# Placement of the output-projection weight prefetch in the sync engine's program over the last attention pairs

A Trainium2 kernel in raw Bass, reviewed for correctness before it was run.

## The reference

~~~python
import numpy as np
import jax
import jax.numpy as jnp
def _softmax(x, axis=-1):
    return jax.nn.softmax(x, axis=axis)
def _gelu(x):
    return jax.nn.gelu(x, approximate=True)
def _silu(x):
    return jax.nn.silu(x)
def _sigmoid(x):
    return jax.nn.sigmoid(x)
def _layernorm(x, axis=-1, eps=1e-05):
    m = jnp.mean(x, axis=axis, keepdims=True)
    v = jnp.var(x, axis=axis, keepdims=True)
    return (x - m) / jnp.sqrt(v + eps)
def _scatter_add(tgt, idx, src, axis=0):
    return tgt.at[idx].add(src)
def _segment_sum(src, seg, n):
    return jax.ops.segment_sum(src, seg, n)
kernel_name = 'mk_adaln_d1_jaxref_r4_9a39cb'
def setup_inputs(seed: int=0):
    np.random.seed(seed)
    _w = jnp.asarray
    def _L0_attn_setup():
        import jax, jax.numpy as jnp
        import numpy as np
        B, S, D = (2, 512, 1024)
        H = 32
        HD = D // H
        THETA = 10000.0
        def _rope_cos_sin(seq_len, head_dim, theta=THETA):
            inv = 1.0 / theta ** (np.arange(0, head_dim, 2)[:head_dim // 2].astype(np.float32) / head_dim)
            t = np.arange(seq_len)
            f = np.outer(t, inv).astype(np.float32)
            return (jnp.asarray(np.cos(f)), jnp.asarray(np.sin(f)))
        def _apply_rotary(x, cos, sin):
            xr = x.astype(jnp.float32).reshape(*x.shape[:-1], HD // 2, 2)
            x0, x1 = (xr[..., 0], xr[..., 1])
            c = cos[None, :, None, :]
            s = sin[None, :, None, :]
            o0 = x0 * c - x1 * s
            o1 = x0 * s + x1 * c
            return jnp.stack((o0, o1), axis=-1).reshape(*x.shape[:-1], HD)
        key = jax.random.key(seed)
        ks = jax.random.split(key, 5)
        std = 0.02
        return {'x': jax.random.normal(ks[0], (B, S, D), dtype=jnp.float32), 'wq': jax.random.normal(ks[1], (D, D), dtype=jnp.float32) * std, 'wk': jax.random.normal(ks[2], (D, D), dtype=jnp.float32) * std, 'wv': jax.random.normal(ks[3], (D, D), dtype=jnp.float32) * std, 'wo': jax.random.normal(ks[4], (D, D), dtype=jnp.float32) * std}
    _L0_attn_in = _L0_attn_setup()
    def _L0_ffn_setup():
        import jax, jax.numpy as jnp
        import numpy as np
        B, S, D, O, E, R = (4, 512, 1024, 1024, 8, 16)
        SCALING = 32.0 / 16.0
        MAX_THRESHOLD = 0.125
        key = jax.random.key(seed)
        ks = jax.random.split(key, 8)
        return {'x': jax.random.normal(ks[0], (B, S, D), jnp.float32), 'W_base': jax.random.normal(ks[1], (O, D), jnp.float32) * (1.0 / np.sqrt(D)), 'b_base': jax.random.normal(ks[2], (O,), jnp.float32) * 0.02, 'W_gate': jax.random.normal(ks[3], (E, D), jnp.float32) * (1.0 / np.sqrt(D)), 'W_thr': jax.random.normal(ks[4], (D,), jnp.float32) * (1.0 / np.sqrt(D)), 'b_thr': jax.random.normal(ks[5], (1,), jnp.float32) * 0.02, 'A_w': jax.random.normal(ks[6], (E, R, D), jnp.float32) * (1.0 / np.sqrt(D)), 'B_w': jax.random.normal(ks[7], (E, O, R), jnp.float32) * (1.0 / np.sqrt(R))}
    _L0_ffn_in = _L0_ffn_setup()
    _L0_c = _w((lambda *s: np.random.randn(*s).astype(np.float32) * 0.05)(2, 1024))
    _L0_wmod = _w((lambda *s: np.random.randn(*s).astype(np.float32) * 0.05)(1024, 6 * 1024) * 1024 ** (-0.5))
    _d = {'L0_attn_x': _L0_attn_in['x'], 'L0_attn_wq': _L0_attn_in['wq'], 'L0_attn_wk': _L0_attn_in['wk'], 'L0_attn_wv': _L0_attn_in['wv'], 'L0_attn_wo': _L0_attn_in['wo'], 'L0_ffn_W_base': _L0_ffn_in['W_base'], 'L0_ffn_b_base': _L0_ffn_in['b_base'], 'L0_ffn_W_gate': _L0_ffn_in['W_gate'], 'L0_ffn_W_thr': _L0_ffn_in['W_thr'], 'L0_ffn_b_thr': _L0_ffn_in['b_thr'], 'L0_ffn_A_w': _L0_ffn_in['A_w'], 'L0_ffn_B_w': _L0_ffn_in['B_w'], 'L0_c': _L0_c, 'L0_wmod': _L0_wmod}
    _x0 = _d['L0_attn_x']
    _d['L0_attn_x'] = jax.random.normal(jax.random.fold_in(jax.random.key(seed), 1), (2, 1024, 1024), dtype=_x0.dtype)
    del _x0
    return _d
def reference(L0_attn_x, L0_attn_wq, L0_attn_wk, L0_attn_wv, L0_attn_wo, L0_ffn_W_base, L0_ffn_b_base, L0_ffn_W_gate, L0_ffn_W_thr, L0_ffn_b_thr, L0_ffn_A_w, L0_ffn_B_w, L0_c, L0_wmod):
    def _L0_attn_ref(x, wq, wk, wv, wo):
        import jax, jax.numpy as jnp
        import numpy as np
        B, S, D = (2, 512, 1024)
        H = 32
        HD = D // H
        THETA = 10000.0
        def _rope_cos_sin(seq_len, head_dim, theta=THETA):
            inv = 1.0 / theta ** (np.arange(0, head_dim, 2)[:head_dim // 2].astype(np.float32) / head_dim)
            t = np.arange(seq_len)
            f = np.outer(t, inv).astype(np.float32)
            return (jnp.asarray(np.cos(f)), jnp.asarray(np.sin(f)))
        def _apply_rotary(x, cos, sin):
            xr = x.astype(jnp.float32).reshape(*x.shape[:-1], HD // 2, 2)
            x0, x1 = (xr[..., 0], xr[..., 1])
            c = cos[None, :, None, :]
            s = sin[None, :, None, :]
            o0 = x0 * c - x1 * s
            o1 = x0 * s + x1 * c
            return jnp.stack((o0, o1), axis=-1).reshape(*x.shape[:-1], HD)
        b, s, d = x.shape
        q = (x @ wq).reshape(b, s, H, HD)
        k = (x @ wk).reshape(b, s, H, HD)
        v = (x @ wv).reshape(b, s, H, HD)
        cos, sin = _rope_cos_sin(s, HD)
        q = _apply_rotary(q, cos, sin)
        k = _apply_rotary(k, cos, sin)
        scale = 1.0 / jnp.sqrt(jnp.float32(HD))
        scores = jnp.einsum('bqhd,bkhd->bhqk', q, k) * scale
        causal = jnp.tril(jnp.ones((s, s), dtype=bool))
        scores = jnp.where(causal[None, None], scores, jnp.finfo(scores.dtype).min)
        probs = jax.nn.softmax(scores, axis=-1)
        out = jnp.einsum('bhqk,bkhd->bqhd', probs, v).reshape(b, s, d)
        return out @ wo
    def _L0_ffn_ref(x, W_base, b_base, W_gate, W_thr, b_thr, A_w, B_w):
        import jax, jax.numpy as jnp
        import numpy as np
        B, S, D, O, E, R = (4, 512, 1024, 1024, 8, 16)
        SCALING = 32.0 / 16.0
        MAX_THRESHOLD = 0.125
        base = jnp.einsum('bsd,od->bso', x, W_base) + b_base
        xf = x.reshape(-1, D)
        gate = jax.nn.softmax(xf @ W_gate.T, axis=-1)
        thr = jax.nn.sigmoid(xf @ W_thr + b_thr[0]) * MAX_THRESHOLD
        adapted = gate - thr[:, None]
        selected = (adapted >= 0).astype(x.dtype)
        w = adapted * selected
        wsum = jnp.sum(w, axis=-1, keepdims=True)
        wsum = jnp.where(wsum == 0, jnp.ones_like(wsum), wsum)
        w = w / wsum
        h = jnp.einsum('nd,erd->ner', xf, A_w)
        moe = jnp.einsum('ner,ne,eor->no', h, w, B_w) * SCALING
        return base + moe.reshape(base.shape)
    x = L0_attn_x
    mod = (_silu(L0_c) @ L0_wmod).reshape(L0_c.shape[0], 6, 1, -1)
    sa, ca, ga, sb, cb, gb = (mod[:, 0], mod[:, 1], mod[:, 2], mod[:, 3], mod[:, 4], mod[:, 5])
    ga = (2 * (ga >= 0) - 1) * jnp.maximum(jnp.abs(ga), 0.25)
    gb = (2 * (gb >= 0) - 1) * jnp.maximum(jnp.abs(gb), 0.25)
    h = _layernorm(x, axis=-1) * (1 + ca) + sa
    x = x + ga * _L0_attn_ref(h, L0_attn_wq, L0_attn_wk, L0_attn_wv, L0_attn_wo)
    h = _layernorm(x, axis=-1) * (1 + cb) + sb
    x = x + gb * _L0_ffn_ref(h, L0_ffn_W_base, L0_ffn_b_base, L0_ffn_W_gate, L0_ffn_W_thr, L0_ffn_b_thr, L0_ffn_A_w, L0_ffn_B_w)
    return x
_drawn_inputs = setup_inputs
def setup_inputs(seed=0):
    import zlib
    import numpy as np
    out = dict(_drawn_inputs(seed))
    spreads = {}
    factors = {'L0_attn_wq': 8.0,
     'L0_attn_wk': 8.0,
     'L0_attn_wv': 5.878,
     'L0_attn_wo': 5.886,
     'L0_ffn_b_base': 38.988,
     'L0_ffn_W_thr': 4.677}
    for name, (base, spread) in spreads.items():
        noise = np.random.default_rng([zlib.crc32(name.encode()), seed]).standard_normal(out[name].shape)
        drawn = base * np.exp(spread * noise) if base else spread * noise
        out[name] = jnp.asarray(drawn.astype(out[name].dtype))
    for name, factor in factors.items():
        out[name] = (out[name] * factor).astype(out[name].dtype)
    return out
~~~

## The kernel before

This version deadlocked:

~~~text
DeadlockException: Deadlock detected!
simulate(): machine quiescent with 29 timeline(s) still parked — deadlock:
  core 0 I-14113: parked on SemWait { wait: SyncWait { sync_type: semaphore, id: 174, ant_name: Some("wo_ld0"), wait_mode: sem_ge_imm, wait_value: Some(16), wait_reg: None }, receive_overhead_ns: 4 }
  core 0 I-1450: parked on SemWait { wait: SyncWait { sync_type: semaphore, id: 167, ant_name: Some("at_ok"), wait_mode: sem_ge_imm, wait_value: Some(60), wait_reg: None }, receive_overhead_ns: 0 }
  core 0 I-18023: parked on SemWait { wait: SyncWait { sync_type: semaphore, id: 155, ant_name: Some("row_ok"), wait_mode: sem_ge_imm, wait_value: Some(753), wait_reg: None }, receive_overhead_ns: 11 }
  core 0 I-19687: parked on SemWait { wait: SyncWait { sync_type: semaphore, id: 177, ant_name: Some("wo_hi_ok"), wait_mode: sem_ge_imm, wait_value: Some(1), wait_reg: None }, receive_overhead_ns: 35 }
  core 0 I-19689: parked on DeviceAcquire { device: Engine { engine: Pool, component: WAIT_STAGE }, role: OTHER, parts: DeviceParts { mask: 65535, mode: 0 } }
  core 0 I-19691: parked on DeviceAcquire { device: Engine { engine: Pool, component: WAIT_STAGE }, role: OTHER, parts: DeviceParts { mask: 65535, mode: 0 } }
  core 0 I-19693: parked on DeviceAcquire { device: Engine { engine: Pool, component: WAIT_STAGE }, role: OTHER, parts: DeviceParts { mask: 65535, mode: 0 } }
[cut]
~~~

Parts that the change does not touch are left out, as marked.

~~~python
from contextlib import ExitStack
import concourse.bass as bass
from concourse import mybir
F32 = mybir.dt.float32
F32R = mybir.dt.float32r
BF16 = mybir.dt.bfloat16
ALU = mybir.AluOpType
ACT = mybir.ActivationFunctionType
AX_X = mybir.AxisListType.X
P = 128
B, S, D = 2, 1024, 1024
H, HD = 32, 32
GH = P // HD
G = H // GH
NT = S // P
KT = D // P
BANK = 512
E_, R_ = 8, 16
ER = E_ * R_
EPS = 1e-5
SCALING = 2.0
MAX_THRESHOLD = 0.125
LEAST = -3e38
MASKED = -1e30
SCALE = HD ** -0.5
AGW = ER + 10
MODC = 6 * D // BANK
FIRST_MOD = 2 * D // BANK
GATE_CHUNKS = [k for k in range(MODC) if k * BANK // D in (2, 5)]
T = B * G
PAIRS = 2 * T
HALF = HD // 2
TILES = [(c, kt) for c in range(2) for kt in range(4 * (c + 1))]
NU = len(TILES)
DIAGS = [i for i, (c, kt) in enumerate(TILES) if kt >= 4 * c]
ROWS = [(qt, part, h) for qt in range(NT) for part in range(qt // 4 + 1) for h in range(2)]
NR = len(ROWS)
EARLY_ROWS = sum(qt < 4 for qt, _, _ in ROWS)
ROW_SLOTS = {2: 3, 3: 3, 4: 2, 5: 3, 6: 3, 7: 2, 8: 3, 9: 3, 10: 2}
FIRST_ROW = {s: sum(n for q, n in ROW_SLOTS.items() if q < s) for s in ROW_SLOTS}
M0_SLOT = 8
assert sum(ROW_SLOTS.values()) == NR
NORM_STEPS = [("stats", 0), ("norm", 1), (("turn", 0), 3), (("scale", 0), 3), (("turn", 1), 4), (("split", 0), 4),
# ... lines 44 to 83 left out
LN_U = 2 * G - 2
NORM_AT = {}
# ... lines 86 to 88 left out
SPILL = range(2 * NU, max(NORM_AT) + 1)
# ... lines 90 to 104 left out
def ring_order():
    ring = [("tab", k) for k in range(4)]
    def before(b):
# ... lines 108 to 112 left out
        ring.append(("m", u0, 0))
    for u in range(PAIRS):
        if u % (2 * G) == 0:
            before(u // (2 * G))
# ... lines 117 to 126 left out
RING = ring_order()
PLACE = {u: i for i, u in enumerate(RING)}
assert len(PLACE) == len(RING)
def adaln_block(nc, x_in, wq, wk, wv, wo, W_base, b_base, W_gate, W_thr, b_thr, A_w, B_w, c_in, wmod,
                rope_c, ident_c, mask_c, sel_c, out):
    attn_dram = nc.dram_tensor("attn_scratch", [D, B * S], F32, kind="Internal").ap()
    mod_dram = nc.dram_tensor("mod_scratch", [B, 6 * D], F32, kind="Internal").ap()
# ... lines 134 to 136 left out
    with outer:
        def sem(name):
            return outer.enter_context(nc.semaphore(name))
        def keep(name, shape, dt):
            return outer.enter_context(nc.sbuf_tensor(name, shape, dt))
        def psum(name, cols):
            return outer.enter_context(nc.psum_tensor(name, [P, cols], F32))
# ... lines 144 to 158 left out
        wm_more = start.enter_context(nc.sbuf_tensor("wm_more", [P, 2, KT, BANK], F32))
        x_start = start.enter_context(nc.sbuf_tensor("x_start", [P, 2, D], F32))
        h_start = start.enter_context(nc.sbuf_tensor("h_start", [P, 2, BANK], F32))
        start.enter_context(nc.sbuf_tensor("gap_start", [P, 2, BANK], F32))
        wm_one = start.enter_context(nc.sbuf_tensor("wm_one", [P, KT, BANK], F32))
        start.close()
        phase_a = ExitStack()
        def sb(name, shape, dt):
            return phase_a.enter_context(nc.sbuf_tensor(name, shape, dt))
# ... lines 168 to 215 left out
        def sb2(name, shape, dt):
            return phase_b.enter_context(nc.sbuf_tensor(name, shape, dt))
# ... lines 218 to 274 left out
        w_ld = [sem(f"w_ld{j}") for j in range(3)]
        qk_hi_ok = sem("qk_hi_ok")
        qk_lo_ok = sem("qk_lo_ok")
        v_hi_ok = sem("v_hi_ok")
        v_lo_ok = sem("v_lo_ok")
        proj_mm = sem("proj_mm")
        rope_mul = sem("rope_mul")
# ... lines 282 to 346 left out
        STACKING = 12 * 16
# ... lines 348 to 356 left out
        UNITS = unit
        GATE_STEPS = 8
# ... lines 359 to 404 left out
        def load_early(sp):
            for c in range(2):
                stacked_all(sp, PAIRS - 1, c)
            sp.wait_ge(proj_mm, 6 * T)
            for i in range(len(stage)):
# ... lines 410 to 413 left out
        def phase_b_sync(sp):
# ... lines 415 to 420 left out
            sp.wait_ge(a_lo_ok, 1)
            sp.wait_ge(at_ok, 2 * PAIRS)
            load_a(sp, 1)
            for b in range(B):
# ... lines 425 to 428 left out
            load_x(1, 1)
            for x in range(2 * PAIRS - 2, 2 * PAIRS):
                chunk_stored(sp, x)
            sp.wait_ge(st_lo, UNITS)
# ... lines 433 to 449 left out
        def phase_b_tensor(pe):
            pe.wait_ge(mcol2_ld, 32)
            pe.wait_ge(pv_ev, 2 * PAIRS)
            pe.transpose(ps_pv[:, 0:4 * KT], mcol_rows[:, :], ident[0:4 * KT, 0:4 * KT]).then_inc(mcol2_t, 1)
            def turn_weights(part):
                for n, i, kind, k, half, bank in turned(part):
                    if n == 0:
                        pe.wait_ge(max_ok, NR * PAIRS)
                        pe.wait_ge(m_ok, 2 * PAIRS)
                        pe.wait_ge(vT_ok, 2 * T)
                        pe.wait_ge(mcol, 2)
# ... lines 461 to 525 left out
            pe.wait_ge(wo_lo_ok, KT)
            pe.wait_ge(ex_ok, NU * PAIRS)
            project(0, lambda: turn_weights(0))
            turn_weights(1)
# ... lines 530 to 652 left out
                dve.wait_ge(out_ok, i + 1)
                dve.wait_ge(y_ok, i + 1)
                if has_next:
                    dve.tensor_tensor(xn[:, :], ps_s[1][:, :], bias[:, :], ALU.add).then_inc(y_ev, 1)
                else:
                    for cols, done in ((slice(0, BANK), y_ev), (slice(BANK, D), last_y)):
                        dve.tensor_tensor(xn[:, cols], ps_s[1][:, cols], bias[:, cols], ALU.add).then_inc(done, 1)
                    dve.wait_ge(last_y, 1)
                    dve.wait_ge(late_ld, 16 * (B + 1))
                    dve.tensor_tensor(xn[:, cols], xn[:, cols], gb[:, b, cols], ALU.mult).then_inc(last_y, 1)
                    dve.wait_ge(last_y, 2)
                    dve.tensor_tensor(x1[:, e, cols], x1[:, e, cols], xn[:, cols], ALU.add).then_inc(last_ok, 1)
            def rest_weights(part):
                for n, i, kind, k, half, bank in turned(part):
                    rows = piece_cols(kind, k)
                    hi, lo = piece(kind, k, half)
                    dve.wait_ge(st_hi, n + 1)
                    dve.tensor_tensor(lo, bank[:, 0:4 * rows].rearrange("p (k n) -> p k n", k=4),
                                      hi.bitcast(F32), ALU.subtract).then_inc(st_lo, 1)
            dve.wait_ge(wo_lo_ok, KT)
            rest_weights(0)
            dve.wait_ge(rows_ld, 16 * (B + 1))
            dve.tensor_scalar(bthr[:, 1:2], bthr[:, 0:1], -1.0, None, ALU.mult).then_inc(rows_ok, 1)
            dve.wait_ge(rows_ok, 1)
            residual(0, 0, 0, 0)
            norm(0, 0)
            rest_weights(1)
            rest_weights(2)
            modulate(0, 0)
            dve.wait_ge(late_ld, 16 * (B + 1))
            tile_loops(dve, body)
        def phase_b_gpsimd(pool):
            pool.sem_inc(out_ok, 1)
            def rsqrt(j):
                pool.wait_ge(b_st, j + 1)
                pool.tensor_tensor(vareps[:, :], mv[:, 1:2], eps[:, :], ALU.add).then_inc(b_ve, 1)
                pool.wait_ge(b_ve, j + 1)
                pool.tensor_tensor(rstd[:, :], vareps[:, :], minus_half[:, :], ALU.pow).then_inc(b_rs, 1)
            def split_a(i):
                pool.wait_ge(a_hi_ok, i + 1)
                pool.tensor_tensor(a_lo[:, :, :], a_raw[:, :, :], a_hi[:, :, :].bitcast(F32),
                                   ALU.subtract).then_inc(a_lo_ok, 1)
            def split_h(j):
                for half in range(2):
                    pool.wait_ge(h2_hi_ok, 2 * j + half + 1)
                    hi = h2_hi[:, 4 * half:4 * half + 4, :]
                    pool.tensor_tensor(h2_lo[:, 4 * half:4 * half + 4, :], h2t[:, :].rearrange("p (k t) -> p k t", k=4),
                                       hi.bitcast(F32), ALU.subtract).then_inc(h2_lo_ok, 1)
            def body(hp, e, b, bj, has_next, has_next2):
                i = tile_of(hp, e)
                if has_next:
                    rsqrt(i + 1)
                if has_next2:
                    split_a(i + 2)
                if has_next:
                    split_h(i + 1)
                pool.wait_ge(y_ev, i + 2)
                cols = slice(0, D if has_next else BANK)
                pool.tensor_tensor(xn[:, cols], xn[:, cols], gb[:, b, cols], ALU.mult).then_inc(y_gated, 1)
                pool.wait_ge(y_gated, i + 1)
                pool.tensor_tensor(x1[:, e, cols], x1[:, e, cols], xn[:, cols], ALU.add).then_inc(out_ok, 1)
            split_a(0)
            split_a(1)
            rsqrt(0)
            split_h(0)
            pool.wait_ge(late_ld, 16 * (B + 1))
            tile_loops(pool, body)
        def own(eng):
            eng.wait_ge(c_t, 1)
        block = outer.enter_context(nc.Block())
        def wm_at(k):
            return k if k < FIRST_MOD else k % 2
        def stacked_all(eng, u, c):
            eng.wait_ge(stacked[u % 2][c], STACKING * (u // 2 + 1))
        def chunk_stored(eng, x):
            eng.wait_ge(at_st[x % 2], 16 * (x // 2 + 1))
        @block.sync
        def _(sp):
            sp.dma_start(ident[:, :], ident_c).then_inc(const_ld, 16)
            sp.dma_start(c_rows[:, :], c_in.rearrange("b (k p) -> (b k) p", p=P)).then_inc(const_ld, 16)
            sp.dma_start(mask[:, 3 * P:4 * P], mask_c).then_inc(const_ld, 16)
            sp.dma_start(sel[:, :], sel_c).then_inc(const_ld, 16)
            def load_wmod(k):
                if k >= FIRST_MOD:
                    sp.wait_ge(mod_mm, k - FIRST_MOD + 1 if k < FIRST_MOD + 2 else k - 1)
                i = wm_at(k)
                sp.dma_start(wm_buf[i], wmod.rearrange("(k p) n -> p k n", p=P)[
                    :, :, k * BANK:(k + 1) * BANK]).then_inc(wm_ld[i], 16)
            def load_x(b, tt):
                n = b * NT + tt
                if tt >= 2:
                    sp.wait_ge(ln_tr, 2 * (n - 1))
                elif b:
                    for c in range(2):
                        stacked_all(sp, 2 * G - 1, c)
                sp.dma_start(xb[b][:, tt % 2, :], x_rows[n * P:(n + 1) * P, :]).then_inc(ln_x[tt % 2], 16)
            def load_w(j, t):
                g = t % G
                if t:
                    if j < 2:
                        sp.wait_ge(qk_hi_ok, 4 * t - 2 + 2 * j)
                        sp.wait_ge(qk_lo_ok, 4 * t - 2 + 2 * j)
                    else:
                        sp.wait_ge(v_hi_ok, 2 * t)
                        sp.wait_ge(v_lo_ok, 2 * t)
                w = (wq, wk, wv)[j]
                sp.dma_start(w_raw[:, j, :, :], w.rearrange("(k p) n -> p k n", p=P)[
                    :, :, g * P:(g + 1) * P]).then_inc(w_ld[j], 16)
            def stack(u, c0, c1):
                t, p = u // 2, u % 2
                sp.wait_ge(rot_lo, 4 * t + 2 * c1)
                cols = slice(c0 * BANK, c1 * BANK)
                for h in range(2):
                    for e in range(2):
                        at = e * 2 * HD + (2 * p + h) * HALF
                        parts = rot[at:at + HALF, :, :, cols].rearrange("p j a s -> p (j a) s")
                        for r, couple in enumerate((slice(0, 3, 2), slice(1, 3), slice(0, 4, 3))):
                            to = r * HD + e * HALF
                            d = sp.dma_start(stk[to:to + HALF, u % 2, :, h, cols].bitcast(F32), parts[:, couple, :])
                            d.then_inc(stacked[u % 2][c1 - 1], 16)
                return d
            def place_m(u, c):
                sp.wait_ge(m_ok, 2 * u + c + 1)
                for h in range(2):
                    sp.dma_start(stk[3 * HD:3 * HD + 1, u % 2, 0, h, c * BANK:(c + 1) * BANK].rearrange(
                        "o (t q) -> o t q", t=4).bitcast(F32), m_rows[4 * h:4 * h + 4, c, :].bitcast(F32))\
                        .then_inc(m_ld[c], 16)
            def store_attn(x):
                u, c = x // 2, x % 2
                t, p = u // 2, u % 2
                b, g = t // G, t % G
                sp.wait_ge(at_ok, x + 1)
                sp.dma_start(attn_dram[g * P + p * 2 * HD:g * P + (p + 1) * 2 * HD,
                                       b * S + c * BANK:b * S + (c + 1) * BANK],
                             attn[0:2 * HD, x % 2, :]).then_inc(at_st[x % 2], 16)
            def store_mod(k):
                sp.wait_ge(mod_rw, k + 1)
                sp.dma_start(mod_dram[:, k * BANK:(k + 1) * BANK], mod_rows_sb[k]).then_inc(mod_st, 16)
            load_wmod(0)
            load_x(0, 0)
            load_wmod(1)
            load_x(0, 1)
            load_wmod(2)
            load_wmod(3)
            for j in range(3):
                load_w(j, 0)
            sp.dma_start(rope_tab, rope_c).then_inc(rope_ld, 16)
            load_wmod(4)
            load_wmod(5)
            for k in range(FIRST_MOD):
                store_mod(k)
            sp.wait_ge(mod_st, 16 * FIRST_MOD)
            for b in range(B):
                sp.dma_start(mcol_rows[b * 16:(b + 1) * 16, :], mod_dram[b, 0:2 * D].rearrange(
                    "(r p) -> r p", p=P)).then_inc(mcol_ld, 16)
            for i in range(NT):
                if i + 2 < NT:
                    load_x(0, i + 2)
                if i + 6 < MODC:
                    load_wmod(i + 6)
                store_mod(i + FIRST_MOD)
            load_w(0, 1)
            load_w(1, 1)
            load_w(2, 1)
            sp.wait_ge(mod_st, 16 * MODC)
            sp.wait_ge(mod_mm, MODC)
            for b in range(B):
                sp.dma_start(mcol_rows[b * 16:(b + 1) * 16, :], mod_dram[b, 3 * D:5 * D].rearrange(
                    "(r p) -> r p", p=P)).then_inc(mcol2_ld, 16)
            def load_wo(k):
                if k >= 3:
                    sp.wait_ge(wo_lo_ok, k - 2)
                sp.dma_start(wo_raw[k % 3], wo[k * P:(k + 1) * P, :]).then_inc(wo_ld[k % 3], 16)
            for u in range(PAIRS):
                t, p = u // 2, u % 2
                b = u // (2 * G)
                if u % (2 * G) == 0:
                    if b == 0:
                        sp.wait_ge(ln_hi, 2 * NT)
                        sp.wait_ge(ln_lo, 2 * NT)
                        sp.wait_ge(ln_tr, 2 * NT)
                    else:
                        sp.wait_ge(st_ok, NU * (u - 1))
                    stack(u, 0, 1)
                    stack(u, 1, 2)
                    place_m(u, 0)
                has_next = (u + 1) % (2 * G) != 0
                if has_next:
                    if u:
                        sp.wait_ge(st_ok, NU * u)
                    stack(u + 1, 0, 1)
                    if not p:
                        stack(u + 1, 1, 2)
                if u == LN_U:
                    load_x(1, 0)
                    load_x(1, 1)
                place_m(u, 1)
                if u == LN_U:
                    for tt in range(2, NT):
                        load_x(1, tt)
                if u:
                    store_attn(2 * u - 1)
                if has_next and p:
                    stack(u + 1, 1, 2)
                if u == PAIRS - 2:
                    for k in range(3):
                        load_wo(k)
                    load_early(sp)
                    for x in range(4 * G - 2, 4 * G):
                        chunk_stored(sp, x)
                    load_a(sp, 0)
                    for k in range(3, KT):
                        load_wo(k)
                if u % (2 * G) == 0:
                    load_w(0, t + 2)
                    load_w(1, t + 2)
                if not p and t + 2 < T:
                    load_w(2, t + 2)
                if has_next:
                    place_m(u + 1, 0)
                if p and t + 3 < T and t % G < G - 1:
                    load_w(0, t + 3)
                    load_w(1, t + 3)
                store_attn(2 * u)
                if u == 2 * G - 1:
                    store_attn(2 * u + 1)
            store_attn(2 * PAIRS - 1)
            phase_b_sync(sp)
        @block.tensor
        def _(pe):
            pe.wait_ge(const_ld, 64)
            pe.transpose(ps_pv[:, 0:B * KT], c_rows[:, :], ident[0:B * KT, 0:B * KT]).then_inc(c_t, 1)
            def mod_chunk(k):
                if k == 0:
                    pe.wait_ge(c_done, 1)
                pe.wait_ge(wm_ld[wm_at(k)], 16 if k < FIRST_MOD else 16 * ((k - FIRST_MOD) // 2 + 2))
                if k:
                    pe.wait_ge(mod_ev, k)
                for kt in range(KT):
                    j = kt % 4
                    mm = pe.matmul(ps_s[0][j * HD:(j + 1) * HD, 0:BANK], c_pad[:, kt, :], wm_buf[wm_at(k)][:, kt, :],
                                   start=(kt < 4), stop=(kt >= 4), tile_position=(0, j * HD))
                mm.then_inc(mod_mm, 1)
            def mod_rows(k):
                pe.wait_ge(mod_ev, k + 1)
                if k:
                    pe.wait_ge(mod_rw, k)
                pe.matmul(ps_pv[0:B, 0:BANK], sel[:, :], mod_part, start=True, stop=True).then_inc(mod_sum, 1)
            def ln_half(b, tt, half, bank):
                n = b * NT + tt
                pe.wait_ge(ln_xn, n + 1)
                for j in range(4):
                    kt = 4 * half + j
                    mm = pe.transpose(bank[:, j * P:(j + 1) * P], xb[b][:, tt % 2, kt * P:(kt + 1) * P], ident[:, :])
                mm.then_inc(ln_tr, 1)
            def ring_bank(user):
                r = PLACE[user]
                if r >= 2:
                    was = RING[r - 2]
                    if was[0] == "tab":
                        pe.wait_ge(tab_ok, was[1] + 1)
                    elif was[0] == "row":
                        pe.wait_ge(max_ok, NR * was[1] + was[2] + 1)
                    elif was[0] == "m":
                        pe.wait_ge(m_ok, 2 * was[1] + was[2] + 1)
                    elif was[0] == "v":
                        pe.wait_ge(v_ok, 2 * was[1] + was[2] + 1)
                    else:
                        pe.wait_ge(ln_raw[was[2]], was[1] + 1)
                return ps_t[r % 2]
            def rope_turn(k):
                bank = ring_bank(("tab", k))
                pe.wait_ge(rope_wide_ok, 1)
                for j in range(4):
                    mm = pe.transpose(bank[:, j * P:(j + 1) * P], rope_wide[:, k // 2, 4 * (k % 2) + j, :], ident[:, :])
                mm.then_inc(tab_t, 1)
            def chain(t, n, m0, m1):
                b = t // G
                j, c = (n % 2, n // 2) if n < 4 else (2, n - 4)
                cols = slice(c * BANK, (c + 1) * BANK)
                if m0 == 0:
                    pe.wait_ge(ln_hi, 2 * (b * NT + 4 * c + 4))
                    pe.wait_ge(ln_lo, 2 * (b * NT + 4 * c + 4))
                    if n == 0 and t:
                        pe.wait_ge(vT_ok, 2 * t)
                    elif 0 < n < 5:
                        pe.wait_ge(rope_mul, 4 * t + n)
                    elif n == 5:
                        pe.wait_ge(vT_ok, 2 * t + 1)
                    if n < 4:
                        pe.wait_ge(qk_hi_ok, 4 * t + 2 * (j + 1))
                        pe.wait_ge(qk_lo_ok, 4 * t + 2 * (j + 1))
                    else:
                        pe.wait_ge(v_hi_ok, 2 * t + 2)
                        pe.wait_ge(v_lo_ok, 2 * t + 2)
                for m in range(m0, m1):
                    kt, way = m // 3, m % 3
                    w = (w_hi, w_hi, w_lo)[way]
                    h = (hT_hi, hT_lo, hT_hi)[way]
                    mm = pe.matmul(ps_qkv[:, :], w[:, j, kt, :], h[:, kt, cols], start=(m == 0), stop=(m == 3 * KT - 1))
                if m1 == 3 * KT:
                    mm.then_inc(proj_mm, 1)
            def row(u, k):
                qt, part, h = ROWS[k]
                bank = ring_bank(("row", u, k))
                if k == 0 or k == EARLY_ROWS:
                    stacked_all(pe, u, k // EARLY_ROWS)
                c0, c1 = row_cols(k)
                pe.matmul(bank[:, 0:c1 - c0], stk[0:3 * HD, u % 2, 0, h, qt * P:(qt + 1) * P],
                          stk[0:3 * HD, u % 2, 1, h, c0:c1], start=True, stop=True).then_inc(row_ok, 1)
            def turn_m(u, c):
                bank = ring_bank(("m", u, c))
                pe.wait_ge(max_ok, NR * u + (NR if c else EARLY_ROWS))
                pe.transpose(bank[0:8, 0:P], smax[:, u % 2, c, :, :].rearrange("p h t -> p (h t)"),
                             ident[:, :]).then_inc(m_t, 1)
            def turn_v(t, c):
                bank = ring_bank(("v", t, c))
                pe.wait_ge(vT_ok, 2 * t + c + 1)
                for j in range(4):
                    mm = pe.transpose(bank[:, j * P:(j + 1) * P], vT[:, j * P:(j + 1) * P], ident[:, :])
                mm.then_inc(v_t, 1)
            def scores(u, i):
                w = NU * u + i
                c, kt = TILES[i]
                off, n = unit_span(i)
                if u == 0 and i == 0:
                    pe.wait_ge(minus_one, 1)
                    pe.wait_ge(mod_ev, MODC)
                if kt == 0:
                    pe.wait_ge(m_ld[c], 32 * (u + 1))
                if w >= 2:
                    pe.wait_ge(ex_ok, w - 1)
                q0 = c * BANK + off
                for h in range(2):
                    mm = pe.matmul(ps_s[w % 2][:, h * BANK:h * BANK + n],
                                   stk[0:3 * HD + 1, u % 2, 1, h, kt * P:(kt + 1) * P],
                                   stk[0:3 * HD + 1, u % 2, 0, h, q0:q0 + n], start=True, stop=True)
                mm.then_inc(st_ok, 1)
            def values(u, i):
                w = NU * u + i
                t, p = u // 2, u % 2
                c, kt = TILES[i]
                off, n = unit_span(i)
                first, last = kt == 0, kt == 4 * c + 3
                pe.wait_ge(ex_ok, w + 1)
                if first:
                    pe.wait_ge(pv_ev, 2 * u + c)
                if kt % 4 == 0:
                    pe.wait_ge(v_ok, 2 * t + kt // 4 + 1)
                for h in range(2):
                    at = (2 * p + h) * HD
                    pe.matmul(ps_pv[h * HD:(h + 1) * HD, off:BANK], v_all[:, t % 2, kt, at:at + HD],
                              probsT[:, w % 4, h, 0:n], start=first, stop=last, tile_position=(0, h * HD))
                for h in range(2):
                    mm = pe.matmul(ps_pv[(2 + h) * HD:(3 + h) * HD, off:BANK], ones[:, :],
                                   probsT[:, w % 4, h, 0:n], start=first, stop=last, tile_position=(0, (2 + h) * HD))
                mm.then_inc(pv_ok, 1)
            for k in range(FIRST_MOD):
                mod_chunk(k)
                if k:
                    mod_rows(k - 1)
            mod_rows(FIRST_MOD - 1)
            pe.wait_ge(mcol_ld, 32)
            pe.wait_ge(mod_rw, 4)
            pe.transpose(ps_pv[:, 0:4 * KT], mcol_rows[:, :], ident[0:4 * KT, 0:4 * KT]).then_inc(mcol_t, 1)
            for i in range(NT):
                for half in range(2):
                    if i:
                        pe.wait_ge(ln_tt[half], i)
                    ln_half(0, i, half, ps_s[1][:, half * BANK:(half + 1) * BANK])
                mod_chunk(FIRST_MOD + i)
                if i == 0:
                    pe.wait_ge(mcol, 1)
                mod_rows(FIRST_MOD + i)
                if 1 <= i < 3:
                    rope_turn(2 * i - 2)
                    rope_turn(2 * i - 1)
                if 4 <= i < 6:
                    chain(0, i - 4, 0, 3 * KT)
            chain(0, 2, 0, 3 * KT)
            chain(0, 3, 0, 3 * KT)
            pe.wait_ge(mod_rw, MODC)
            for u in range(PAIRS):
                t = u // 2
                if u % (2 * G) == 0:
                    chain(t, 4, 0, 3 * KT)
                    for k in range(EARLY_ROWS):
                        row(u, k)
                    chain(t, 5, 0, 3 * KT)
                    turn_v(t, 0)
                    for k in range(EARLY_ROWS, NR):
                        row(u, k)
                    turn_v(t, 1)
                    turn_m(u, 0)
                for i in range(NU):
                    scores(u, i)
                    if i == 0:
                        turn_m(u, 1)
                    for k in rows_of(u, i):
                        row(u + 1, k)
                    for tt, what in norm_steps(u, i):
                        if what[0] == "turn":
                            ln_half(1, tt, what[1], ring_bank(("ln", tt, what[1])))
                    if i == M0_SLOT + 1 and rows_of(u, 2):
                        turn_m(u + 1, 0)
                    if v_turn(u, i):
                        turn_v(*v_turn(u, i))
                    if chain_part(u, i):
                        chain(*chain_part(u, i))
                    if i:
                        values(u, i - 1)
                    elif u % (2 * G):
                        values(u - 1, NU - 1)
                if u % (2 * G) == 2 * G - 1:
                    values(u, NU - 1)
            phase_b_tensor(pe)
        @block.scalar
        def _(act):
            act.wait_ge(c_t, 1)
            act.activation(c_e[:, :], ps_pv[:, 0:B * KT], ACT.Exp, scale=-1.0).then_inc(c_ex, 1)
            def mod_out(k):
                act.wait_ge(mod_mm, k + 1)
                if k:
                    act.wait_ge(mod_sum, k)
# ... lines 1077 to 1108 left out
            def split_qk(t, n):
# ... lines 1110 to 1114 left out
                act.copy(w_hi[:, j, ks, :].rearrange("p k (e m) -> p k e m", e=2),
                         w_raw[:, j, ks, :].rearrange("p k (m e) -> p k e m", e=2)).then_inc(qk_hi_ok, 1)
            def split_v(t, half):
                act.wait_ge(w_ld[2], 16 * (t + 1))
                if t:
                    act.wait_ge(proj_mm, 6 * t)
                ks = slice(4 * half, 4 * half + 4)
                act.copy(w_hi[:, 2, ks, :], w_raw[:, 2, ks, :]).then_inc(v_hi_ok, 1)
            def rope_table(k):
                act.wait_ge(tab_t, k + 1)
# ... lines 1125 to 1187 left out
            act.wait_ge(mod_st, 16 * MODC)
            for u in range(PAIRS):
                t, p = u // 2, u % 2
                if u % (2 * G) == 0:
# ... lines 1192 to 1200 left out
                for i in range(NU):
# ... lines 1202 to 1231 left out
                    if p and t + 2 < T and t % G < G - 1 and 3 <= i < 7:
                        split_qk(t + 2, i - 3)
                    if u == PAIRS - 2 and 2 <= i < 10:
                        k = i - 2
                        act.wait_ge(wo_ld[k % 3], 16 * (k // 3 + 1))
                        act.wait_ge(proj_mm, 6 * T)
                        act.copy(wo_hi[:, k, :], wo_raw[k % 3]).then_inc(wo_hi_ok, 1)
                    if u == PAIRS - 1 and i == 2:
                        split_a(act, 0)
                    if M0_SLOT + 1 == i and rows_of(u, 2):
# ... lines 1242 to 1246 left out
        def _(dve):
# ... lines 1248 to 1381 left out
            dve.wait_ge(pool_half, 3)
            for u in range(PAIRS):
                t, p = u // 2, u % 2
                if u % (2 * G) == 0:
# ... lines 1386 to 1414 left out
        def _(pool):
# ... lines 1416 to 1436 left out
            def rest_qk(t, n):
                j, half = n // 2, n % 2
                pool.wait_ge(qk_hi_ok, 4 * t + n + 1)
                ks = slice(4 * half, 4 * half + 4)
                pool.tensor_tensor(w_lo[:, j, ks, :].rearrange("p k (e m) -> p k e m", e=2),
                                   w_raw[:, j, ks, :].rearrange("p k (m e) -> p k e m", e=2),
                                   w_hi[:, j, ks, :].rearrange("p k (e m) -> p k e m", e=2).bitcast(F32),
                                   ALU.subtract).then_inc(qk_lo_ok, 1)
            def rest_v(t, half):
                pool.wait_ge(v_hi_ok, 2 * t + half + 1)
                ks = slice(4 * half, 4 * half + 4)
                pool.tensor_tensor(w_lo[:, 2, ks, :], w_raw[:, 2, ks, :], w_hi[:, 2, ks, :].bitcast(F32),
                                   ALU.subtract).then_inc(v_lo_ok, 1)
            def rope_widen():
                pool.wait_ge(rope_ld, 16)
# ... lines 1452 to 1491 left out
            for n in (2, 3):
                rope_total(0, n)
                rest_rot(0, n)
            for u in range(PAIRS):
                t, p = u // 2, u % 2
                if u % (2 * G) == 0:
# ... lines 1498 to 1502 left out
                for i in range(NU):
# ... lines 1504 to 1516 left out
                    if p and t + 2 < T and t % G < G - 1 and 3 <= i < 7:
                        rest_qk(t + 2, i - 3)
                    if u == PAIRS - 2 and 2 <= i < 10:
                        k = i - 2
                        pool.wait_ge(wo_hi_ok, k + 1)
# ... lines 1522 to 1530 left out
_INS = ['L0_attn_x', 'L0_attn_wq', 'L0_attn_wk', 'L0_attn_wv', 'L0_attn_wo', 'L0_ffn_W_base', 'L0_ffn_b_base',
# ... lines 1532 to 1547 left out
def kernel(**inputs):
# ... lines 1549 to 1553 left out
    for name, a in [(n, inputs[n]) for n in _INS] + list(shape_constants().items()):
        a = np.ascontiguousarray(a)
        arrays[f"in_{name}_dram"] = a
        args.append(nc.dram_tensor(f"in_{name}_dram", a.shape, mybir.dt.from_np(a.dtype), kind="ExternalInput").ap())
    args.append(nc.dram_tensor("out_0_dram", (B, S, D), F32, kind="ExternalOutput").ap())
# ... lines 1559 to 1562 left out
~~~

## The change

The eight row blocks of `wo` are loaded and split into high and low parts while the last attention pairs still run, so the output projection can start without waiting for them. The first three blocks are now loaded one pair earlier, at `u == PAIRS - 3`, once every read of the raw q, k and v weights has been signalled. The next three follow at `u == PAIRS - 2`, ahead of the attention store, and the last two follow the early phase-B loads. The scalar and Pool engines then find each block ready at its slot, and the sync program no longer waits on a store that itself waits on them.

~~~diff
--- before.py
+++ after.py
@@ -849,20 +849,21 @@
                 place_m(u, 1)
                 if u == LN_U:
                     for tt in range(2, NT):
                         load_x(1, tt)
+                if u == PAIRS - 2:
+                    for k in range(3, 6):
+                        load_wo(k)
                 if u:
                     store_attn(2 * u - 1)
                 if has_next and p:
                     stack(u + 1, 1, 2)
                 if u == PAIRS - 2:
-                    for k in range(3):
-                        load_wo(k)
                     load_early(sp)
                     for x in range(4 * G - 2, 4 * G):
                         chunk_stored(sp, x)
                     load_a(sp, 0)
-                    for k in range(3, KT):
+                    for k in range(6, KT):
                         load_wo(k)
                 if u % (2 * G) == 0:
                     load_w(0, t + 2)
                     load_w(1, t + 2)
@@ -872,8 +873,15 @@
                     place_m(u + 1, 0)
                 if p and t + 3 < T and t % G < G - 1:
                     load_w(0, t + 3)
                     load_w(1, t + 3)
+                if u == PAIRS - 3:
+                    sp.wait_ge(qk_hi_ok, 4 * T)
+                    sp.wait_ge(qk_lo_ok, 4 * T)
+                    sp.wait_ge(v_hi_ok, 2 * T)
+                    sp.wait_ge(v_lo_ok, 2 * T)
+                    for k in range(3):
+                        load_wo(k)
                 store_attn(2 * u)
                 if u == 2 * G - 1:
                     store_attn(2 * u + 1)
             store_attn(2 * PAIRS - 1)
~~~

## The check

The check is the build for the chip, then a run in the instruction-level simulator with its race detector on. The run must end, and the outputs must be finite and agree with the reference within bounds. The ways it can end:

A. it passes
B. a data race: two accesses to the same memory (SBUF, PSUM or DRAM) that nothing orders, a PSUM bank conflict among them
C. a semaphore race: a wait that different increments can meet, or an increment or clear that is not ordered with a wait and can change what the wait sees
D. deadlock or hang: instructions wait on each other for ever, whether the build finds the cycle, the simulator stops, or the run times out
E. NaN or inf turns up in an output or on the way
F. wrong values: finite, but they differ from the reference by more than the check allows
G. a read of memory that was never written or still holds another tile's data, or an access out of bounds
H. the build refuses the kernel: no space, an operand or instruction that the hardware rules do not allow, or a check of the builder such as low-precision accumulation
I. the chip stops the program with an error

## The review, before the run

Numbers used: T=16, PAIRS=32, NU=12, NR=24, KT=8.

**Old cycle.** At u=30, i=2, ACT waited for `wo_ld[0]` ≥ 16. SP had not issued that load, because `store_attn(59)` came first and was parked on `at_ok` ≥ 60. Pool was parked on `wo_hi_ok` ≥ 1. DVE had already reached `row_ok` 753, which is row 8 of u=31 in slot 5. So `at_ok` 60 depends on ACT or Pool work behind those waits.

**New order on SP.**
- u=29: `place_m(30,0)`, the four new waits, `load_wo(0..2)`, `store_attn(58)`.
- u=30: stacks for 31, `place_m(30,1)`, `load_wo(3..5)`, `store_attn(59)`, `load_early`, `load_a(sp, 0)`, `load_wo(6..7)`, `place_m(31,0)`, `store_attn(60)`.

**New waits at u=29.**
- `qk_hi_ok` and `qk_lo_ok` rise by 4 per t, so 4T=64 is their final value. The t=15 splits run at u=27, i=3..6 (`p and t + 2 < T`, t=13).
- `v_hi_ok` and `v_lo_ok` rise by 2 per t, ending at 32. `load_w(2, t + 2)` at u=2t already needs the splits of v(t+1), so v(15) must be split around u=28.
- All four are therefore met without anything SP has yet to issue. No later increment can blur them.

**Slots at u=30.**
- Blocks k=0..2 (i=2..4) are already loaded.
- `load_wo(3)`, `(4)` and `(5)` need `wo_lo_ok` 1, 2 and 3, produced by Pool at i=2, 3 and 4. ACT needs those blocks at i=5, 6 and 7.
- ACT and Pool can thus run through i=7 without `store_attn(59)`.

**Is `at_ok` 60 reached by then?** On odd u, `store_attn(2 * u - 1)` precedes `stack(u + 1, 1, 2)`, and PE needs that stack for row 8 at i=5. Scores for i=6, ACT's exponentials and Pool's `rest_qk` at i=6 would all stall if `at_ok` came later. Since those trips work, the increment falls no later than about i=6. SP then reaches `load_wo(6)`, which needs `wo_lo_ok` 4, and `load_wo(7)`, which needs 5. ACT consumes them at i=8 and 9.

**Other SP dependencies.**
- `scores(30,4)` needs `place_m(30,1)`, which still precedes the waiting loads.
- `place_m(31,0)` needs `turn_m(31,0)` at PE slot 9 and is first used at u=31.
- Chunk 60 reuses the buffer of store 58, issued at u=29. Chunk 61 needs store 59, and its last values run at u=31, i=0.
- `chunk_stored` for 30 and 31 asks for 256 on counters already far past it.

**Buffer reuse.** `wo_raw[k % 3]` is rewritten only after `wo_lo_ok` k-2. Pool increments that after waiting on `wo_hi_ok`, so both readers are finished. Each `wo_ld` semaphore has one load in flight at a time.

The new waits fit `wo_raw` lying over `w_raw`: three blocks of 1024 floats, read only by the hi and lo splits. The earlier `load_w` transfers are ordered through `w_ld` and the splits.

`wo_hi` and `wo_lo` have the size of `hT_hi` and `hT_lo`. ACT waits `proj_mm` 6T before writing, and Pool follows through `wo_hi_ok`. PE and DVE wait `wo_lo_ok` ≥ KT before phase B.

**Numerics and builder.** No arithmetic, shape or operand changes. Each `wo` block still goes to its own k.

**Least trust.** The hidden layout and the bodies of `load_early` and `load_a` deserve the least trust. The earlier run stopped before the `wo` copies executed, so an alias of `wo_raw`, `wo_hi` or the stage buffers with live attention data would show only now. The slot of chain(15,5) is also hidden. ACT waits for it at u=30, i=2, and PE must be able to finish it by then.

Chances: A 0.66, B 0.13, C 0.03, D 0.10, E 0.01, F 0.04, G 0.02, H 0.01, I 0.00.

Forecast: A

## The result

The version failed with a data race.

~~~text
RaceCondition: Single-core race (core 0)
WRITE(attn) without proper synchronization with prior op READ(attn) that updates at_st1 to 512, but this WRITE only waited on at_st1 >= 496. The prior op is SDMA packets on HWDGE queue of SP (qSPDynamicHW) engines 0,1,2,3,4,5,6,7,8,9,10,11,12,13,14,15 (#1077 on engine 0).
Prior Instruction I-1496 :  SP DMACopy wait:S[at_ok]>=62 out=[dt.float32@attn_scratch_set+1836544:[[2048, 64], [1, 512]]] in=[dt.float32@attn_set+512:[[1024, 64], [1, 512]]] queue=qSPDynamicHW mode=Copy oob_is_err=True cce_op=AluOpType.bypass single_packet=False ant_dge_precooked=False  update:S[at_st1]+=16
Current Instruction I-19720 :  PL TensorTensor wait:S[at_st1]>=496 out=[dt.float32@attn_set+512:[[1024, 64], [1, 512]]] in=[dt.float32@pv_sb_set+512:[[1024, 64], [1, 512]], dt.float32@rinv_set+512:[[1024, 64], [1, 512]]] op=AluOpType.mult  update:S[at_ok]++1
~~~

## The repair

A later version passed the same check. Against the failing version:

~~~diff
--- before.py
+++ after.py
@@ -847,19 +847,19 @@
                     load_x(1, 0)
                     load_x(1, 1)
                 place_m(u, 1)
                 if u == LN_U:
                     for tt in range(2, NT):
                         load_x(1, tt)
                 if u == PAIRS - 2:
                     for k in range(3, 6):
                         load_wo(k)
-                if u:
+                if u % (2 * G):
                     store_attn(2 * u - 1)
                 if has_next and p:
                     stack(u + 1, 1, 2)
                 if u == PAIRS - 2:
                     load_early(sp)
                     for x in range(4 * G - 2, 4 * G):
                         chunk_stored(sp, x)
                     load_a(sp, 0)
                     for k in range(6, KT):
~~~

## Why

The fault is a chunk that is stored twice, which puts the `at_st` semaphore of the odd chunks one store ahead of its waits.

**The two stores.** With G = 8, `2 * G` is 16 and PAIRS is 32. At u = 15 the SP loop runs `if u == 2 * G - 1:` followed by `store_attn(2 * u + 1)`, which stores chunk 31. At u = 16 the line `if u:` lets `store_attn(2 * u - 1)` run, which is chunk 31 again. Its wait on `at_ok` ≥ 32 is already met, so it goes straight out and adds another 16 to `at_st[1]`.

**The count.** `chunk_stored` waits on `at_st[x % 2]` for `16 * (x // 2 + 1)`. That equals "store x has landed" only if store x is the (x // 2 + 1)-th store on that semaphore.
- For x = 61 the wait is 16 × 31 = 496.
- Before store 61, the stores of 1, 3, …, 59 give 30 increments, and the duplicate makes 31. The semaphore can therefore reach 496 with store 61 still unfinished.
- Store 61 takes the semaphore to 512.

These are the numbers in the message. The prior operation waits `S[at_ok]>=62`, so it is `store_attn(61)`, and it takes `at_st1` to 512. The Pool multiply writes the second `attn` slot after waiting only for 496. That value is the wait for store 61, so the multiply writes chunk 63, the next user of the slot. The wait is already satisfied by store 59 plus the duplicate, so nothing orders the write after store 61's read.

**Relation to the change.** Both store lines stand in the version before, unchanged. The moved `load_wo` calls do not touch `at_st`. The earlier run stopped in a deadlock before this write. This run got as far as chunk 63's write, so it passed the place where the old one stopped.

**The repair.** The only shown change is `if u % (2 * G):` in place of `if u:`. It skips u = 0 as before, and now u = 16 too. The odd stores become 1 to 29 at u = 1 to 15, 31 at u = 15, 33 to 61 at u = 17 to 31, and 63 after the loop. Each happens once, so store 61 takes the semaphore to exactly 496. This cures the fault: the wait means what it says again, and a redundant transfer is gone. The repaired version passed.

**Not settled.** By the same arithmetic, the waits on odd stores from 33 on were one store early, yet only the last pair was reported. A possible reason is that in other trips later DMAs on the same queue feed work that precedes the Pool write. At u = 31 `has_next` is false, so no `stack` or `place_m` comes between store 61 and `store_attn(2 * u)`. This is inference, not run.

The phase-B wait for chunk 63 asks for 512, which store 61 alone would have met. What follows it is partly left out, and no message shows harm there. Nor did the tool report the duplicate's own read of the slot, which chunk 33's wait for 256 does not cover.

## On a chip

It can do harm on a chip: the Pool could overwrite the `attn` slot while store 61 still reads it, sending chunk 63's values to chunk 61's rows in `attn_scratch`. The Trainium skill, "DMA: Bandwidth & Descriptors", says that only a DMA's full completion increment shows its data has landed, and the code's wait can be met without store 61. Whether the timing ever lets it happen is not run; most of pair 31 lies between the two accesses.

## The review in hindsight

The review forecast A. Its gap lay behind "Chunk 60 reuses the buffer of store 58, issued at u=29. Chunk 61 needs store 59, and its last values run at u=31, i=0." Those statements hold, but they checked where the stores are issued and took for granted that `16 * (x // 2 + 1)` identifies store x. It listed the calls of `store_attn` for u=29 and u=30, not over all u.

Listing them would have shown it. `store_attn(2 * u + 1)` at u = 15 and `store_attn(2 * u - 1)` under `if u:` at u = 16 both give 31, so 33 odd stores stand against 32 odd chunks. Both lines, and the body of `chunk_stored`, are printed.

The line that `chunk_stored` for 30 and 31 finds counters "already far past it" looked only for too few increments, never for too many. The memory hazard that the review named, hidden aliases of `wo_raw`, `wo_hi` or the stage buffers, is not this cause. The Pool write itself is in left-out lines, but the count needs only the SP program.

## What to carry to other kernels

When a wait on a shared counter identifies an event by its number, list every increment over all trips, boundary trips included, and check that each event happens exactly once. Under greater-or-equal waits an extra increment stops nothing: every later wait can pass one event early. When a change removes a deadlock, code after the old stopping point may be checked for the first time, so review the unchanged lines there as well, and the earlier lines whose counts they rely on: here the second store of chunk 31, at u = 16, came long before that point.
